# A change to a kernel

A Trainium2 kernel in raw Bass. Each change is traced through the code before it is run; then its result is given, and at the end why.

## The inputs

The reference program's inputs, by name, type and shape:

~~~text
x: float32 [8, 128, 128]
ctx_768: float32 [8, 77, 96]
L0_xattn_q_w: float32 [128, 128]
L0_xattn_q_b: float32 [128]
L0_xattn_kv_w: float32 [96, 256]
L0_xattn_kv_b: float32 [256]
L0_xattn_proj_w: float32 [128, 128]
L0_xattn_proj_b: float32 [128]
L0_ffn_norm_scale: float32 [128]
L0_ffn_wg: float32 [128, 16]
L0_ffn_bg: float32 [16]
L0_ffn_w1: float32 [16, 128, 256]
L0_ffn_b1: float32 [16, 256]
L0_ffn_w2: float32 [16, 128, 128]
L0_ffn_b2: float32 [16, 128]
L1_xattn_Wq: float32 [128, 1024]
L1_xattn_Wk: float32 [96, 1024]
L1_xattn_Wv: float32 [96, 1024]
L1_xattn_Wo: float32 [1024, 128]
L1_xattn_bo: float32 [128]
L1_ffn_Wr: float32 [128, 8]
L1_ffn_br: float32 [8]
L1_ffn_W1: float32 [8, 128, 512]
L1_ffn_b1: float32 [8, 512]
L1_ffn_W2: float32 [8, 512, 128]
L1_ffn_b2: float32 [8, 128]
~~~

## The kernel

This version passes the check below. Parts that the changes do not touch are left out, as marked.

~~~python
from contextlib import ExitStack
import numpy as np
import concourse.bass as bass
from concourse import mybir
ALU = mybir.AluOpType
ACT = mybir.ActivationFunctionType
F32 = mybir.dt.float32
I32 = mybir.dt.int32
U32 = mybir.dt.uint32
AX_X = mybir.AxisListType.X
B = 8
T = 128
D = 128
M = 77
DC = 96
NH = 16
HD = (8, 64)
NG = 4
GH = NH // NG
GM = GH * M
E = (16, 8)
TOPK = (4, 1)
CAND = 8
REGION = CAND + 1
TILES = (48, 16)
FF = (128, 512)
WCOL = (2 * 128 + 128 + 2, 512 + 512 + 4)
EPS = 1e-5
# ... lines 29 to 36 stand in the diff
C_ONE = C_LT + 128
C_IOTA = C_ONE + 128
C_HEAD = C_IOTA + 48
C_RB = C_HEAD + 4
C_PL = C_RB + 16
C_PL_W = 3 + 16
C_NH = C_PL + 2 * C_PL_W
C_ALL = C_NH + 1
def shape_constants():
    c = np.zeros((128, C_ALL), np.float32)
    p = np.arange(128)
    c[:, C_ID:C_ID + 128] = np.eye(128)
    c[:, C_LT:C_LT + 128] = p[:, None] < p[None, :]
    c[:, C_ONE:C_ONE + 128] = 1
    c[:, C_IOTA:C_IOTA + 48] = np.arange(48)
    c[:, C_HEAD:C_HEAD + 4] = (p[:, None] % 32) // 8 == np.arange(4)[None, :]
    c[:, C_RB:C_RB + 16] = np.arange(16) * REGION * 128
    for layer in range(2):
# ... lines 55 to 62 left out
def plan_banks():
    job, count = {}, {}
    def use(bank, *what):
        count[bank] = count.get(bank, 0) + 1
        job[(bank, *what)] = count[bank]
# ... lines 68 to 71 left out
    for n in range(2):
        use(f"S{n}", "xT0", n)
    for n in range(2):
        use(f"S{2 + n}", "q0", n)
    def scores(layer, b):
        for g in range(NG):
            use(f"S{g}", "scores", layer, b, g)
    def attention(layer):
        for b in range(B + 3):
# ... lines 81 to 90 left out
            if b < B:
                use("T0", "pT", layer, b, 0)
            if 0 <= b - 2 < B:
                use("M", "xnT", layer, b - 2)
            if b < B:
                use("T1", "pT", layer, b, 1)
            if 0 <= b - 1 < B:
                use("O" if layer else "M", "proj", layer, b - 1)
            if b < B:
                use("O", "pv", layer, b, 0)
                use("T0", "pT", layer, b, 2)
            if 0 <= b - 2 < B:
                use("M", "logits", layer, b - 2)
            if b < B:
                if layer:
                    use("O", "pv", layer, b, 1)
                use("T1", "pT", layer, b, 3)
            if 0 <= b - 3 < B:
                use("M", "rank", layer, b - 3)
            if b + 1 < B:
                scores(layer, b + 1)
            if layer and b < B:
                use("M", "pv", layer, b, 2)
                use("O", "pv", layer, b, 3)
    def tables(layer):
        use("O", "count", layer)
        use("O", "pos", layer)
        use("O", "table", layer)
        use("M", "start", layer)
        for n in range(2):
            use(f"T{n}", "gT", layer, n)
# ... lines 122 to 130 stand in the diff
        use(f"S{n % 4}", "k1", n)
        if n == 7:
            tables(0)
    loop(0)
    for n in range(16):
        use(f"S{n % 4}", "v1", n)
    use("M", "xT", 0)
    use("M", "q", 0, 0)
    use("M", "q", 0, 1)
    scores(1, 0)
    attention(1)
# ... lines 142 to 148 stand in the diff
    rows = (REGION * E[0] + 1) * 128
    xs_dram = nc.dram_tensor("dispatched", [rows, D], F32, kind="Internal").ap()
    ys_dram = [nc.dram_tensor(f"expert_out{n}", [TILES[n] * 128, D], F32, kind="Internal").ap() for n in range(2)]
    with ExitStack() as ctx:
        def sb(name, shape, dt=F32):
            return ctx.enter_context(nc.sbuf_tensor(name, shape, dt))
        def sem(name):
            return ctx.enter_context(nc.semaphore(name))
        bank = {n: ctx.enter_context(nc.psum_tensor(f"bank_{n}", [128, 512], F32))
                for n in ("S0", "S1", "S2", "S3", "T0", "T1", "O", "M")}
        filled = {n: sem(f"filled_{n}") for n in bank}
        freed = {n: sem(f"freed_{n}") for n in bank}
        C = sb("C", [128, C_ALL])
        ident = C[:, C_ID:C_ID + 128]
        before = C[:, C_LT:C_LT + 128]
        ones = C[:, C_ONE:C_ONE + 128]
# ... lines 165 to 176 left out
        pw_sb = sb("pw_sb", [128, 128])
        pb_sb = sb("pb_sb", [128, 128])
        ns_sb = sb("ns_sb", [128, 128])
        wg_sb = sb("wg_sb", [128, 16])
        bg_sb = sb("bg_sb", [128, 16])
        b20_sb = sb("b20_sb", [16, 128])
        Wq_sb = sb("Wq_sb", [128, 1024])
        Wk_sb = sb("Wk_sb", [DC, 1024])
        Wv_sb = sb("Wv_sb", [DC, 1024])
        Wo_sb = sb("Wo_sb", [128, 8, 128])
        bo_sb = sb("bo_sb", [128, 128])
        Wr_sb = sb("Wr_sb", [128, 8])
        br_sb = sb("br_sb", [128, 8])
        b21_sb = sb("b21_sb", [8, 128])
        wr_l, br_l, b2_l = (wg_sb, Wr_sb), (bg_sb, br_sb), (b20_sb, b21_sb)
        QT0 = sb("QT0", [128, B * T])
# ... lines 193 to 199 stand in the diff
        scratch = sb("scratch", [128, 2 * NG * GM])
        P = scratch[:].rearrange("p (s g c) -> p s g c", s=2, g=NG)
        PT = sb("PT", [M, NG, GH * 128])
        negmax = sb("negmax", [128, NG, GH])
        recip = sb("recip", [128, NG, NH])
        OS = sb("OS", [128, NH * 64])
        OT = sb("OT", [128, 8, 128])
        XNT = sb("XNT", [128, 128])
        zeros = sb("zeros", [128, 128])
        st6 = sb("st6", [128, B, 6])
        mv = sb("mv", [128, B, 2])
        var_eps = sb("var_eps", [128, B])
        rstd = sb("rstd", [128, B])
        rms = sb("rms", [128, B])
        rrms = sb("rrms", [128, B])
        lg = sb("lg", [128, 16])
# ... lines 216 to 223 left out
        mask = sb("mask", [128, B, 16])
        mcum = sb("mcum", [128, B, 16])
        posm = sb("posm", [128, 16])
        prod = sb("prod", [128, 4, 16])
        slot_f = sb("slot_f", [128, B, 4])
        slot_u = sb("slot_u", [128, B, 4], U32)
        gfp = sb("gfp", [128, B, 4, 16])
        gf = sb("gf", [128, B, 16])
        mexp = sb("mexp", [128, 16, CAND])
        act_c = sb("act_c", [128, 1])
        act_bc = sb("act_bc", [128, 128])
        pos_c = sb("pos_c", [128, 1])
        ohj = sb("ohj", [128, 48])
        table = sb("table", [1, 96], I32)
        region_shift = sb("region_shift", [128, 16])
        red = sb("red", [128, B, 4])
# ... lines 240 to 248 stand in the diff
        hs = sb("hs", [128, 8, 128])
        h1 = (ha, hb)
        yo = sb("yo", [128, 8, 128])
        ld_x = [sem(f"ld_x{n}") for n in range(2)]
        ld_a = sem("ld_a")
        ld_b = sem("ld_b")
        ld_c = sem("ld_c")
        dve_step = sem("dve_step")
        pool_step = sem("pool_step")
        ones_v = sem("ones_v")
        zero_set = sem("zero_set")
        zeroed = [sem(f"zeroed{n}") for n in range(REGION)]
        xb_ready = sem("xb_ready")
        ln_stats = sem("ln_stats")
        ln_rstd = sem("ln_rstd")
        xa_ready = sem("xa_ready")
        exp_done = sem("exp_done")
        rt_stats = sem("rt_stats")
        rt_rstd = sem("rt_rstd")
        xn_ready = sem("xn_ready")
        vdif_ready = sem("vdif_ready")
        vexp_ready = sem("vexp_ready")
        mask_ready = sem("mask_ready")
        slot_ready = sem("slot_ready")
        scattered = [sem(f"scattered{n}") for n in range(2)]
        gf_ready = sem("gf_ready")
        mexp_ready = sem("mexp_ready")
        act_ready = sem("act_ready")
        ohj_ready = sem("ohj_ready")
        yslot_ready = sem("yslot_ready")
# ... lines 279 to 287 stand in the diff
        y_out = [[sem(f"y_out{n}_{half}") for half in range(2)] for n in range(2)]
        hu_ready = sem("hu_ready")
        out_done = sem("out_done")
        def J(b, *what):
            return job[(b, *what)]
        def obank(layer, what):
            return "O" if layer else "M"
        def pvbank(layer, g):
            return "M" if layer and g == 2 else "O"
        def pvjob(layer, b, g):
            bk = pvbank(layer, g)
            return bk, J(bk, "pv", layer, b, g if layer else 0)
        S_OFF = (0, B * NG)
# ... lines 301 to 338 stand in the diff
            for u in range(unit):
                engine.dma_start(wbuf[:, unit * q + u, :],
                                 wp[bass.ds(experts[u], 1), :, :].rearrange("e p n -> p (e n)"))\
                    .then_inc(w_in[layer][q], 16)
        block = ctx.enter_context(nc.Block())
        @block.sync
        def _(sp):
            xv = x.rearrange("b t d -> t b d")
            sp.dma_start(X[:, 0:4, :], xv[:, 0:4, :]).then_inc(ld_x[0], 16)
            sp.dma_start(X[:, 4:8, :], xv[:, 4:8, :]).then_inc(ld_x[1], 16)
            sp.dma_start(qw_sb[:], q_w).then_inc(ld_a, 16)
            sp.dma_start(qb_sb[:], q_b).then_inc(ld_a, 16)
            sp.dma_start(pb_sb[:], proj_b.partition_broadcast(128)).then_inc(ld_b, 16)
            sp.dma_start(pw_sb[:], proj_w).then_inc(ld_b, 16)
            sp.dma_start(ns_sb[:], norm_s.partition_broadcast(128)).then_inc(ld_b, 16)
            sp.dma_start(wg_sb[:], wg).then_inc(ld_b, 16)
            sp.dma_start(bg_sb[:], bg.partition_broadcast(128)).then_inc(ld_b, 16)
            sp.dma_start(b20_sb[:], b2_0).then_inc(ld_b, 16)
            sp.wait_ge(zero_set, 1)
            xz = xs_dram[0:REGION * E[0] * 128, :].rearrange("(e r p) d -> r p e d", r=REGION, p=128)
            for r in range(REGION):
                sp.dma_start(xz[r], zeros[:, None, :].to_broadcast([128, E[0], D])).then_inc(zeroed[r], 16)
            sp.dma_start(xs_dram[REGION * E[0] * 128:rows, :], zeros[:, :]).then_inc(zeroed[REGION - 1], 16)
            sp.dma_start(Wk_sb[:], Wk).then_inc(ld_c, 16)
            sp.dma_start(Wv_sb[:], Wv).then_inc(ld_c, 16)
            sp.dma_start(Wq_sb[:], Wq).then_inc(ld_c, 16)
            sp.dma_start(Wo_sb[:], Wo).then_inc(ld_c, 16)
            sp.dma_start(bo_sb[:], bo.partition_broadcast(128)).then_inc(ld_c, 16)
            sp.dma_start(Wr_sb[:], Wr).then_inc(ld_c, 16)
            sp.dma_start(br_sb[:], br.partition_broadcast(128)).then_inc(ld_c, 16)
            sp.dma_start(b21_sb[:], b2_1).then_inc(ld_c, 16)
            for layer in range(2):
                sp.wait_ge(freed["O"], J("O", "table", layer))
                def step(i, p, first, last):
                    if layer == 0 and not last:
# ... lines 374 to 387 stand in the diff
            steps = [0]
            def link(ins):
                steps[0] += 1
                ins.then_inc(pool_step, 1)
# ... lines 392 to 398 stand in the diff
            pool.wait_ge(ld_a, LD_A)
            pool.wait_ge(ln_stats, 1)
            for b in range(B):
                ins = rsqrt_eps(rstd[:, b:b + 1], var_eps[:, b:b + 1], mv[:, b, 1:2], 1)
                ins.then_inc(ln_rstd, 1)
            pool.wait_ge(ld_b, LD_B)
            for b in range(B):
                nc.gpsimd.tensor_tensor(XB[:, b, :], X[:, b, :], pb_sb[:], ALU.add).then_inc(xb_ready, 1)
            def route_rstd(layer, b):
                pool.wait_ge(rt_stats, layer * B + b + 1)
                if layer == 0:
                    link(rsqrt_eps(rstd[:, b:b + 1], var_eps[:, b:b + 1], mv[:, b, 1:2], 1))
                    link(nc.gpsimd.tensor_scalar(rms[:, b:b + 1], mv[:, b, 1:2], rstd[:, b:b + 1], rstd[:, b:b + 1],
                                                 ALU.mult, ALU.mult))
                    rsqrt_eps(rrms[:, b:b + 1], var_eps[:, b:b + 1], rms[:, b:b + 1], 1).then_inc(rt_rstd, 1)
                else:
                    rsqrt_eps(rstd[:, b:b + 1], var_eps[:, b:b + 1], mv[:, b, 1:2], 1).then_inc(rt_rstd, 1)
            def scatter(layer, b):
# ... lines 417 to 419 left out
                for k in range(TOPK[layer]):
                    nc.gpsimd.indirect_dma_start(
                        out=xs_dram, out_offset=bass.IndirectOffsetOnAxis(ap=slot_u[:, b, k:k + 1], axis=0),
                        in_=XN[:, b, :], in_offset=None).then_inc(scattered[layer], 16)
            def gather(layer, b):
                if b >= 2:
                    pool.wait_ge(combined, layer * B + b - 1)
                for k in range(TOPK[layer]):
                    nc.gpsimd.indirect_dma_start(
                        out=G[:, b % 2, k, :], out_offset=None, in_=ys_dram[layer],
                        in_offset=bass.IndirectOffsetOnAxis(ap=yslot[:, b, k:k + 1], axis=0))\
                        .then_inc(gathered[b % 2], 16)
            def ln_pow(b):
                pool.wait_ge(ln_stats, b + 2)
                rsqrt_eps(rstd[:, b:b + 1], var_eps[:, b:b + 1], mv[:, b, 1:2], 1).then_inc(ln_rstd, 1)
            for b in range(B + 3):
                if 0 <= b - 1 < B:
                    route_rstd(0, b - 1)
                if 0 <= b - 3 < B:
# ... lines 439 to 452 stand in the diff
            pool.wait_ge(zeroed[REGION - 1], 32)
# ... lines 454 to 460 stand in the diff
            gather(0, 2)
            ln_pow(1)
            for b in range(B + 3):
                if b + 3 < B:
                    gather(0, b + 3)
                if b + 2 < B:
                    ln_pow(b + 2)
                if 0 <= b - 1 < B:
                    route_rstd(1, b - 1)
                if 0 <= b - 3 < B:
                    scatter(1, b - 3)
            pool.wait_ge(freed["O"], J("O", "table", 1))
            pool.wait_ge(scattered[1], 16 * B * TOPK[1])
# ... lines 474 to 480 stand in the diff
        @block.scalar
        def _(act):
            act.dma_start(C[:], cst).then_inc(ld_a, 16)
            act.dma_start(ctx_sb[:], ctxT).then_inc(ld_a, 16)
            act.dma_start(kvw_sb[:], kv_w).then_inc(ld_a, 16)
            act.dma_start(kvb_sb[:], kv_b).then_inc(ld_a, 16)
            def copy_out(bk, n, dst, src, func=ACT.Copy, **kw):
# ... lines 488 to 494 stand in the diff
                         bank[bk][0:M, :].rearrange("p (b h d) -> p b h d", b=4, h=NH))
            copy_out("S0", J("S0", "xT0", 0), XT0[:, 0:512], bank["S0"][:])
            copy_out("S2", J("S2", "q0", 0), QT0[:, 0:512], bank["S2"][:], ACT.Identity, bias=qb_sb[:, 0:1])
            def exps(layer, b, g):
                act.wait_ge(freed[f"S{g}"], J(f"S{g}", "scores", layer, b, g))
                pg = P[:, b % 2, g, :]
                nc.scalar.activation(pg, pg, ACT.Exp, scale=float(HD[layer]) ** -0.5).then_inc(exp_done, 1)
            def pT_out(layer, b, g):
                if b > 0:
                    bk, n = pvjob(layer, b - 1, g)
                    act.wait_ge(filled[bk], n)
                elif layer:
                    bk, n = pvjob(0, B - 1, g)
                    act.wait_ge(filled[bk], n)
                bk = f"T{g % 2}"
# ... lines 510 to 514 left out
            def q_out(b, n):
                if b >= 2:
                    act.wait_ge(filled["S3"], J("S3", "scores", 1, b - 2, 3))
# ... lines 518 to 560 left out
                        exps(layer, b + 1, 2)
                        exps(layer, b + 1, 3)
            def gT_out(layer):
                for n in range(2):
                    bk = f"T{n}"
                    copy_out(bk, J(bk, "gT", layer, n), gfT[0:E[layer], 512 * n:512 * n + 512],
                             bank[bk][0:E[layer], :])
            attention(0)
            for n in range(16):
                bk = f"S{n % 4}"
                c, half = n // 2, n % 2
                copy_out(bk, J(bk, "k1", n), K1[:, c, 308 * half:308 * half + 308], bank[bk][:, 0:308])
                if n == 7:
                    gT_out(0)
            def expert_steps(layer):
                unit = UNIT[layer]
# ... lines 577 to 615 stand in the diff
                bk = f"S{n % 4}"
                b, half = n // 2, n % 2
                copy_out(bk, J(bk, "v1", n), V1[:, b, 8 * half:8 * half + 8, 0:64],
                         bank[bk][0:M, :].rearrange("p (h d) -> p h d", h=8))
            xT_out(0)
            q_out(0, 0)
            q_out(0, 1)
            attention(1)
            gT_out(1)
            expert_loop(act, expert_steps(1), 1, LAG_Y[1])
            for b in range(B):
                act.wait_ge(combined, B + b + 1)
                act.dma_start(out[b], X[:, b, :]).then_inc(out_done, 16)
        @block.vector
        def _(dve):
            steps = [0]
# ... lines 632 to 654 left out
            dve.wait_ge(filled["S1"], J("S1", "xT0", 1))
            nc.vector.tensor_copy(XT0[:, 512:1024], bank["S1"][:]).then_inc(freed["S1"], 1)
            dve.wait_ge(filled["S3"], J("S3", "q0", 1))
            nc.vector.tensor_scalar(QT0[:, 512:1024], bank["S3"][:], qb_sb[:, 0:1], None, ALU.add)\
                .then_inc(freed["S3"], 1)
            def shift(layer, b, g):
                bk = f"S{g}"
# ... lines 662 to 664 left out
                tb = f"T{g % 2}"
                if b >= 2:
                    dve.wait_ge(filled[tb], J(tb, "pT", layer, b - 2, g))
                elif layer:
                    dve.wait_ge(filled[tb], J(tb, "pT", 0, B - 2 + b, g))
# ... lines 670 to 672 left out
            def pv_out(layer, b, g):
                bk, n = pvjob(layer, b, g)
                d = HD[layer]
                heads = GH if layer else NH
# ... lines 677 to 714 left out
                nc.vector.tensor_tensor(lg[:, 0:e], bank["M"][:, 0:e], br_l[layer][:, 0:e], ALU.add)\
# ... lines 716 to 739 left out
                nc.vector.tensor_tensor(posm[:, 0:e], bank["M"][:, 0:e], C[:, C_RB:C_RB + e], ALU.add)\
# ... lines 741 to 746 left out
            def combine(layer, b):
# ... lines 748 to 750 left out
                per = 16 * k
                total = per * (b // 2 + 1) + (16 * TOPK[0] * (B // 2) if layer else 0)
# ... lines 753 to 798 left out
            def tables(layer):
# ... lines 800 to 802 left out
                nt = TILES[layer]
# ... lines 804 to 812 left out
                dve.wait_ge(filled["O"], J("O", "count", layer))
                nc.vector.tensor_tensor(act_c[0:nc_, :], bank["O"][0:nc_, 0:1], C[0:nc_, o:o + 1], ALU.is_gt)\
                    .then_inc(freed["O"], 1)
                dve.wait_ge(freed["O"], J("O", "count", layer))
# ... lines 817 to 819 left out
                nc.vector.tensor_copy(pos_c[0:nc_, :], bank["O"][0:nc_, 0:1]).then_inc(freed["O"], 1)
# ... lines 821 to 823 left out
                dve.wait_ge(filled["O"], J("O", "table", layer))
                nc.vector.tensor_scalar(table[0:1, 0:nt], bank["O"][0:1, 0:nt], float(REGION * e), None, ALU.add)
                ins = nc.vector.tensor_copy(table[0:1, nt:2 * nt], bank["O"][0:1, nt:2 * nt])
                ins.then_inc(freed["O"], 1)
                dve.wait_ge(freed["O"], J("O", "table", layer))
                dve.wait_ge(filled["M"], J("M", "start", layer))
                nc.vector.tensor_tensor(region_shift[:, 0:e], bank["M"][:, 0:e], C[:, C_RB:C_RB + e], ALU.subtract)\
# ... lines 831 to 845 left out
                for b in range(B):
                    ins = nc.vector.tensor_reduce(gf[:, b, 0:e], gfp[:, b, 0:k, 0:e].rearrange("p k e -> p e k"),
                                                  AX_X, ALU.add)
                ins.then_inc(gf_ready, 1)
            def base(layer):
                if layer == 0:
                    link(nc.vector.tensor_tensor(XR[:], XR[:], XF[:], ALU.add))
                for n in range(2):
                    bk = f"T{n}"
                    dve.wait_ge(filled[bk], J(bk, "b2", layer, n))
                    xr = XR[:, 4 * n:4 * n + 4, :]
                    nc.vector.tensor_tensor(xr, bank[bk][:].rearrange("p (b d) -> p b d", b=4), xr, ALU.add)\
                        .then_inc(freed[bk], 1)
                dve.wait_ge(freed["T1"], J("T1", "b2", layer, 1))
            attention(0)
            tables(0)
# ... lines 862 to 877 stand in the diff
                                                        w0[:, wt, 384:385], LIMIT, ALU.add, ALU.min)
                                ins = nc.vector.tensor_scalar(hb[:, v, :], bank[hbk][:, 256 * u + 128:256 * u + 256],
                                                              w0[:, wt, 385:386], LIMIT + 1.0, ALU.add, ALU.min)
                        else:
                            for c in range(4):
# ... lines 883 to 898 stand in the diff
            dve.wait_ge(ld_c, LD_C)
            combine(0, 0)
            combine(0, 1)
            attn_norm(0)
            attn_norm(1)
            attention(1)
            tables(1)
            base(1)
            expert_loop(dve, expert_steps(1), 1, LAG_H)
            for b in range(B):
                combine(1, b)
        @block.tensor
        def _(pe):
            def use(bk, n):
                if n > 1:
                    pe.wait_ge(freed[bk], n - 1)
# ... lines 915 to 929 left out
            for n in range(2):
                bk = f"S{n}"
                o = use(bk, J(bk, "xT0", n))
                for c in range(4):
                    pe.wait_ge(xa_ready, 4 * n + c + 1)
                    ins = nc.tensor.transpose(o[:, 128 * c:128 * c + 128], XA[:, 4 * n + c, :], ident)
                ins.then_inc(filled[bk], 1)
            for n in range(2):
                bk = f"S{2 + n}"
                o = use(bk, J(bk, "q0", n))
                pe.wait_ge(freed[f"S{n}"], J(f"S{n}", "xT0", n))
                nc.tensor.matmul(o[:], qw_sb[:], XT0[:, 512 * n:512 * n + 512], start=True, stop=True)\
                    .then_inc(filled[bk], 1)
            def scores(layer, b):
                if layer == 0 and b == 0:
                    for n in range(2):
                        pe.wait_ge(freed[f"T{n}"], J(f"T{n}", "k0", n))
                        pe.wait_ge(freed[f"S{2 + n}"], J(f"S{2 + n}", "q0", n))
                for g in range(NG):
                    use(f"S{g}", J(f"S{g}", "scores", layer, b, g))
                if layer == 0:
                    for g in range(NG):
                        r = slice(32 * g, 32 * g + 32)
                        nc.tensor.matmul(bank[f"S{g}"][:, 0:GM], QT0[r, T * b:T * b + T],
                                         KX0[r, :, M * b:M * b + M], start=True, stop=True)\
                            .then_inc(filled[f"S{g}"], 1)
                else:
                    pe.wait_ge(freed["M"], J("M", "q", b, 1))
                    if b == 0:
                        for n in range(4):
                            pe.wait_ge(freed[f"S{n}"], J(f"S{n}", "k1", 12 + n))
                    for h in range(NH):
                        r = slice(64 * (h % 2), 64 * (h % 2) + 64)
                        bk = f"S{2 * (h // 8) + h % 2}"
                        j = (h // 2) % 4
                        ins = nc.tensor.matmul(bank[bk][:, M * j:M * j + M], QT1[r, b % 2, h // 2, :],
                                               K1[r, h // 2, M * b:M * b + M], start=True, stop=True)
                        if j == 3:
                            ins.then_inc(filled[bk], 1)
            def probsT(layer, b, g):
                bk = f"T{g % 2}"
                o = use(bk, J(bk, "pT", layer, b, g))
                pe.wait_ge(exp_done, S_OFF[layer] + NG * b + g + 1)
                for j in range(GH):
                    ins = nc.tensor.transpose(o[0:M, 128 * j:128 * j + 128], P[:, b % 2, g, M * j:M * j + M], ident)
                ins.then_inc(filled[bk], 1)
            def pv(layer, b, g):
                bk, n = pvjob(layer, b, g)
                if layer or g == 0:
                    use(bk, n)
                if layer == 0 and b == 0 and g == 0:
# ... lines 981 to 986 stand in the diff
                pe.wait_ge(freed[tb], J(tb, "pT", layer, b, g))
                d = HD[layer] + 1
                for j in range(GH):
                    h = 8 * (g // 2) + 2 * j + g % 2 if layer else GH * g + j
                    c = j if layer else h
                    v = (V0, V1)[layer]
                    ins = nc.tensor.matmul(bank[bk][:, d * c:d * c + d], PT[:, g, 128 * j:128 * j + 128],
                                           v[:, b, h, :], start=True, stop=True)
                if layer or g == NG - 1:
                    ins.then_inc(filled[bk], 1)
            def outT(layer, b, n):
                bk = obank(layer, "oT")
                o = use(bk, J(bk, "oT", layer, b, n))
                if layer:
                    if n == 0:
                        pe.wait_ge(freed["M"], J("M", "pv", 1, b, 2))
                        pe.wait_ge(freed["O"], J("O", "pv", 1, b, 3))
                    for c in range(4):
                        cc = 4 * n + c
                        ins = nc.tensor.transpose(o[:, 128 * c:128 * c + 128], OS[:, 128 * cc:128 * cc + 128], ident)
                else:
                    pe.wait_ge(freed["O"], J("O", "pv", 0, b, 0))
                    ins = nc.tensor.transpose(o[:, 0:128], OS[:, 0:128], ident)
# ... lines 1010 to 1022 left out
            def xnT(layer, b):
                o = use("M", J("M", "xnT", layer, b))
                pe.wait_ge(xn_ready, layer * B + b + 1)
                nc.tensor.transpose(o[:, 0:128], XN[:, b, :], ident).then_inc(filled["M"], 1)
# ... lines 1027 to 1029 left out
                nc.tensor.matmul(o[:, 0:e], XNT[:], wr_l[layer][:], start=True, stop=True).then_inc(filled["M"], 1)
# ... lines 1031 to 1038 left out
            def xT(b):
                o = use("M", J("M", "xT", b))
                pe.wait_ge(xa_ready, B + b + 1)
                nc.tensor.transpose(o[:, 0:128], XA[:, b, :], ident).then_inc(filled["M"], 1)
# ... lines 1043 to 1082 left out
            def tables(layer):
# ... lines 1084 to 1086 left out
                nt = TILES[layer]
                ps = use("O", J("O", "count", layer))
# ... lines 1089 to 1095 left out
                use("O", J("O", "table", layer))
# ... lines 1097 to 1103 left out
                for m in range(2):
                    ps = use(f"T{m}", J(f"T{m}", "gT", layer, m))
                    pe.wait_ge(gf_ready, layer + 1)
                    for c in range(4):
                        ins = nc.tensor.transpose(ps[0:e, 128 * c:128 * c + 128], gf[:, 4 * m + c, 0:e], ident)
# ... lines 1109 to 1114 left out
                                               b2_l[layer][:], start=True, stop=True)
                    ins.then_inc(filled[f"T{m}"], 1)
            scores(0, 0)
            attention(0)
            pe.wait_ge(ld_c, LD_C)
            for n in range(16):
                bk = f"S{n % 4}"
                c, half = n // 2, n % 2
                o = use(bk, J(bk, "k1", n))
                nc.tensor.matmul(o[:, 0:308], Wk_sb[:, 128 * c:128 * c + 128], ctx_sb[:, 308 * half:308 * half + 308],
                                 start=True, stop=True).then_inc(filled[bk], 1)
                if n == 7:
                    tables(0)
            def expert_steps(layer):
                unit = UNIT[layer]
                def step(i, p, first, last):
# ... lines 1131 to 1143 stand in the diff
                        pe.wait_ge(freed[tb], unit_use(tb, layer, i, d, q))
                        pe.wait_ge(freed[hbk], unit_use(hbk, layer, i, d, q) - 1)
                        pe.wait_ge(w_in[layer][q], 16 * unit * i + 16 * unit * (d + 1))
                        wbuf = (w0, w1)[layer]
                        for c in range(4):
                            u, half = (c // 2, c % 2) if layer == 0 else (0, c)
                            ins = nc.tensor.matmul(bank[hbk][:, 128 * c:128 * c + 128],
# ... lines 1151 to 1165 stand in the diff
                            for c in range(4):
                                ins = nc.tensor.matmul(bank[yb][:, 0:128], h1[q % 2][:, c, :],
                                                       w1[:, q, 512 + 128 * c:640 + 128 * c],
                                                       start=(c == 0), stop=(c == 3))
                        ins.then_inc(filled[yb], 1)
                return step
            expert_loop(pe, expert_steps(0), 0, LAG_Y[0])
            for n in range(16):
                bk = f"S{n % 4}"
                b, half = n // 2, n % 2
                o = use(bk, J(bk, "v1", n))
                nc.tensor.matmul(o[0:M, :], ctx_sb[:, M * b:M * b + M], Wv_sb[:, 512 * half:512 * half + 512],
                                 start=True, stop=True).then_inc(filled[bk], 1)
            xT(0)
            q(0, 0)
            q(0, 1)
# ... lines 1182 to 1184 left out
            expert_loop(pe, expert_steps(1), 1, LAG_Y[1])
# ... lines 1186 to 1188 left out
def kernel(x, ctx_768, L0_xattn_q_w, L0_xattn_q_b, L0_xattn_kv_w, L0_xattn_kv_b, L0_xattn_proj_w, L0_xattn_proj_b,
# ... lines 1190 to 1196 left out
    w1, b1 = a(L0_ffn_w1), a(L0_ffn_b1)
    pack0 = np.concatenate([w1[:, :, 0::2], w1[:, :, 1::2], a(L0_ffn_w2), b1[:, 0::2, None], b1[:, 1::2, None]], axis=2)
# ... lines 1199 to 1225 left out
    arrays = {k: np.ascontiguousarray(v) for k, v in arrays.items()}
    nc = bacc.Bacc("TRN2", target_bir_lowering=False, num_devices=1)
    aps = {k: nc.dram_tensor(f"{k}_dram", v.shape, mybir.dt.from_np(v.dtype), kind="ExternalInput").ap()
           for k, v in arrays.items()}
    out = nc.dram_tensor("out_dram", (B, T, D), F32, kind="ExternalOutput").ap()
    build(nc, out=out, **aps)
    r = run_bass_kernel_spmd(nc, [{f"{k}_dram": v for k, v in arrays.items()}], core_ids=[0])
    return r.results[0]["out_dram"]
~~~

## The check

Each version is built for the chip and then run in the instruction-level simulator with its race detector on. The run must end, and the outputs must be finite and agree with the reference within bounds. A version can fail by a data race, a semaphore race, a deadlock, NaN or inf, wrong values, a read of memory that it has not written, or a refusal by the build. The simulator fills memory that was never written with NaN and refuses most reads of bytes that still belong to an earlier tile.

## Change 1, to the kernel above

~~~diff
--- before.py
+++ after.py
@@ -29,8 +29,10 @@
 LIMIT = 7.0
 ALPHA = 1.702
 UNIT = (2, 1)
-DEPTH = 4
-TURNS = tuple(TILES[n] // (UNIT[n] * DEPTH) for n in range(2))
+DEPTH = (8, 4)
+RING = 4
+TURNS = tuple(TILES[n] // (UNIT[n] * DEPTH[n]) for n in range(2))
+STORES = tuple(DEPTH[n] * TURNS[n] // RING for n in range(2))
 LAG_H, LAG_HS, LAG_Y = 1, 2, (3, 2)
 C_ID = 0
 C_LT = C_ID + 128
@@ -122,9 +124,9 @@
         for n in range(2):
             use(f"T{n}", "b2", layer, n)
     def loop(layer):
-        for bank, per in LOOP_USES.items():
+        for bank, share in LOOP_SHARE.items():
             job[(bank, "loop", layer)] = count[bank]
-            count[bank] += per * TURNS[layer]
+            count[bank] += DEPTH[layer] // share * TURNS[layer]
     scores(0, 0)
     attention(0)
     for n in range(16):
@@ -142,7 +144,7 @@
     tables(1)
     loop(1)
     return job
-LOOP_USES = {"T0": 2, "T1": 2, "S0": 1, "S1": 1, "S2": 1, "S3": 1, "O": 2, "M": 2}
+LOOP_SHARE = {"T0": 2, "T1": 2, "S0": 4, "S1": 4, "S2": 4, "S3": 4, "O": 2, "M": 2}
 def build(nc, x, ctxT, cst, q_w, q_b, kv_w, kv_b, proj_w, proj_b, norm_s, wg, bg, wp0, b2_0,
           Wq, Wk, Wv, Wo, bo, Wr, br, wp1, b2_1, out):
     job = plan_banks()
@@ -193,7 +195,10 @@
         KX0 = sb("KX0", [128, GH, B * M])
         V0 = sb("V0", [M, B, NH, HD[0] + 1])
         K1 = sb("K1", [128, 8, B * M])
-        V1 = sb("V1", [M, B, NH, HD[1] + 1])
+        shared = sb("shared", [128, max([B * NH * (HD[1] + 1)] + [DEPTH[n] * UNIT[n] * WCOL[n] for n in range(2)])])
+        V1 = shared[0:M, 0:B * NH * (HD[1] + 1)].rearrange("p (b h d) -> p b h d", b=B, h=NH)
+        w0 = shared[:, 0:DEPTH[0] * UNIT[0] * WCOL[0]].rearrange("p (u c) -> p u c", c=WCOL[0])
+        w1 = shared[:, 0:DEPTH[1] * UNIT[1] * WCOL[1]].rearrange("p (u c) -> p u c", c=WCOL[1])
         XT1 = sb("XT1", [128, 128])
         QT1 = sb("QT1", [128, 2, 8, 128])
         XT0 = QT1[:, 0, :, :].rearrange("p c t -> p (c t)")
@@ -240,9 +245,6 @@
         yslot = sb("yslot", [128, B, 4], U32)
         gfT = sb("gfT", [16, B * 128])
         G = sb("G", [128, 2, 4, 128])
-        wring = sb("wring", [128, DEPTH * max(UNIT[n] * WCOL[n] for n in range(2))])
-        w0 = wring[:, 0:DEPTH * UNIT[0] * WCOL[0]].rearrange("p (u c) -> p u c", c=WCOL[0])
-        w1 = wring[:, 0:DEPTH * UNIT[1] * WCOL[1]].rearrange("p (u c) -> p u c", c=WCOL[1])
         xin = sb("xin", [128, 8, 128])
         xeT = sb("xeT", [128, 4, 128])
         ha, hb, th, hu = (scratch[:, 512 * n:512 * n + 512].rearrange("p (u t) -> p u t", u=4) for n in range(4))
@@ -279,9 +281,9 @@
         base_ready = sem("base_ready")
         gathered = [sem(f"gathered{n}") for n in range(2)]
         combined = sem("combined")
-        x_in = [[sem(f"x_in{n}_{q}") for q in range(DEPTH)] for n in range(2)]
-        w_in = [[sem(f"w_in{n}_{q}") for q in range(DEPTH)] for n in range(2)]
-        x_odd_in = [sem(f"x_odd_in{q}") for q in range(DEPTH)]
+        x_in = [[sem(f"x_in{n}_{q}") for q in range(RING)] for n in range(2)]
+        w_in = [[sem(f"w_in{n}_{q}") for q in range(DEPTH[n])] for n in range(2)]
+        x_odd_in = [sem(f"x_odd_in{q}") for q in range(RING)]
         bias_up = sem("bias_up")
         th_ready = sem("th_ready")
         hs_ready = sem("hs_ready")
@@ -301,38 +303,41 @@
         def tbank(q):
             return f"T{q % 2}"
         def hbank(q):
-            return f"S{q}"
+            return f"S{q % 4}"
         def ybank(q):
             return ("O", "M")[q % 2]
         def unit_use(bk, layer, i, d, q):
-            per = LOOP_USES[bk]
-            return i * per + (J(bk, "loop", layer) + per * d + (q // 2 if per == 2 else 0) + 1)
+            per = DEPTH[layer] // LOOP_SHARE[bk]
+            return i * per + (J(bk, "loop", layer) + per * d + q // LOOP_SHARE[bk] + 1)
+        def unit_count(layer, i, d, q, ring=1):
+            return i * (DEPTH[layer] // ring) + (DEPTH[layer] * d + q) // ring + 1
         def expert_loop(engine, step, layer, deepest):
-            for p in range(DEPTH):
+            for p in range(DEPTH[layer]):
                 step(0, p, True, False)
             with engine.Fori(1, TURNS[layer]) as i:
-                for p in range(DEPTH):
+                for p in range(DEPTH[layer]):
                     step(i, p, False, False)
             for p in range(deepest):
                 step(TURNS[layer], p, False, True)
-        def at(p, lag, first, last):
-            d, q = (p - lag) // DEPTH, (p - lag) % DEPTH
+        def at(layer, p, lag, first, last):
+            d, q = (p - lag) // DEPTH[layer], (p - lag) % DEPTH[layer]
             if first and d < 0 or last and d >= 0:
                 return None
             return d, q
         def load_tokens(engine, layer, i, p, u, first, signal):
             unit = UNIT[layer]
-            row = engine.value_load(table[0:1, bass.ds((i * DEPTH + p) * unit + u, 1)],
+            row = engine.value_load(table[0:1, bass.ds(i * (DEPTH[layer] * unit) + (p * unit + u), 1)],
                                     min_val=0, max_val=REGION * E[layer])
             row = engine.snap(row * 128)
-            if not first:
-                engine.wait_ge(filled[tbank(p)], unit_use(tbank(p), layer, i, -1, p))
-            engine.dma_start(xin[:, unit * p + u, :], xs_dram[bass.ds(row, 128), :]).then_inc(signal, 16)
+            before_it = at(layer, p, RING, first, False)
+            if before_it:
+                engine.wait_ge(filled[tbank(p)], unit_use(tbank(p), layer, i, *before_it))
+            engine.dma_start(xin[:, unit * (p % RING) + u, :], xs_dram[bass.ds(row, 128), :]).then_inc(signal, 16)
         def load_weights(engine, layer, i, d, q, first):
             unit = UNIT[layer]
             wp, wbuf = ((wp0, w0), (wp1, w1))[layer]
             experts = [engine.value_load(
-                table[0:1, bass.ds(i * (DEPTH * unit) + ((DEPTH * d + q) * unit + u + TILES[layer]), 1)],
+                table[0:1, bass.ds(i * (DEPTH[layer] * unit) + ((DEPTH[layer] * d + q) * unit + u + TILES[layer]), 1)],
                 min_val=0, max_val=E[layer] - 1) for u in range(unit)]
             if not first:
                 engine.wait_ge(filled[ybank(q)], unit_use(ybank(q), layer, i, d - 1, q))
@@ -374,14 +379,14 @@
                         if first and p == 0:
                             sp.wait_ge(scattered[0], 16 * B * TOPK[0])
                             sp.wait_ge(zeroed[REGION - 1], 32)
-                        load_tokens(sp, 0, i, p, 1, first, x_odd_in[p])
-                    where = at(p, 1, first, last)
+                        load_tokens(sp, 0, i, p, 1, first, x_odd_in[p % RING])
+                    where = at(layer, p, 1, first, last)
                     if where:
                         load_weights(sp, layer, i, *where, first)
                 expert_loop(sp, step, layer, 1)
             for n in range(2):
                 for half in range(2):
-                    sp.wait_ge(y_out[n][half], 16 * TURNS[n])
+                    sp.wait_ge(y_out[n][half], 16 * STORES[n])
             sp.wait_ge(out_done, 16 * B)
         @block.gpsimd
         def _(pool):
@@ -392,7 +397,6 @@
                 pool.wait_ge(pool_step, steps[0])
             nc.gpsimd.memset(zeros[:], 0.0).then_inc(zero_set, 1)
             nc.gpsimd.memset(V0[:], 1.0).then_inc(ones_v, 1)
-            nc.gpsimd.memset(V1[:], 1.0).then_inc(ones_v, 1)
             def rsqrt_eps(dst, tmp, src, n):
                 link(nc.gpsimd.tensor_scalar(tmp, src, EPS, None, ALU.add))
                 return nc.gpsimd.tensor_tensor(dst, tmp, C[:, C_NH:C_NH + 1].to_broadcast([128, n]) if n > 1 else C[:, C_NH:C_NH + 1], ALU.pow)
@@ -439,14 +443,14 @@
                     scatter(0, b - 3)
             def expert_steps(layer):
                 def step(i, p, first, last):
-                    where = at(p, 2, first, last)
+                    where = at(layer, p, 2, first, last)
                     if layer == 0 and where:
                         d, q = where
                         pool.wait_ge(w_in[0][q], 32 * i + 32 * (d + 1))
                         nc.gpsimd.tensor_tensor(w0[:, 2 * q:2 * q + 2, 385], w0[:, 2 * q:2 * q + 2, 385],
                                                 ones[:, 0:2], ALU.add).then_inc(bias_up, 1)
                     if not last:
-                        load_tokens(pool, layer, i, p, 0, first, x_in[layer][p])
+                        load_tokens(pool, layer, i, p, 0, first, x_in[layer][p % RING])
                 return step
             pool.wait_ge(freed["O"], J("O", "table", 0))
             pool.wait_ge(scattered[0], 16 * B * TOPK[0])
@@ -454,7 +458,8 @@
             expert_loop(pool, expert_steps(0), 0, 2)
             pool.wait_ge(yslot_ready, 1)
             for half in range(2):
-                pool.wait_ge(y_out[0][half], 16 * TURNS[0])
+                pool.wait_ge(y_out[0][half], 16 * STORES[0])
+            nc.gpsimd.memset(V1[:, :, :, HD[1]:HD[1] + 1], 1.0).then_inc(ones_v, 1)
             gather(0, 0)
             gather(0, 1)
             ln_pow(0)
@@ -474,7 +479,7 @@
             expert_loop(pool, expert_steps(1), 1, 0)
             pool.wait_ge(yslot_ready, 2)
             for half in range(2):
-                pool.wait_ge(y_out[1][half], 16 * TURNS[1])
+                pool.wait_ge(y_out[1][half], 16 * STORES[1])
             pool.wait_ge(combined, B)
             for b in range(B):
                 gather(1, b)
@@ -488,7 +493,7 @@
                 act.wait_ge(filled[bk], n)
                 nc.scalar.activation(dst, src, func, **kw).then_inc(freed[bk], 1)
             act.wait_ge(ld_a, LD_A)
-            act.wait_ge(ones_v, 2)
+            act.wait_ge(ones_v, 1)
             for n in range(2):
                 bk = ("O", "M")[n]
                 copy_out(bk, J(bk, "v0", n), V0[:, 4 * n:4 * n + 4, :, 0:8],
@@ -577,39 +582,41 @@
                 w = 128 * unit
                 def step(i, p, first, last):
                     if not last:
-                        if not first or p >= 2:
-                            d, q = (p - 2) // DEPTH, (p - 2) % DEPTH
-                            act.wait_ge(filled[hbank(q)], unit_use(hbank(q), layer, i, d, q))
+                        two_before = at(layer, p, 2, first, False)
+                        if two_before:
+                            hbk = hbank(two_before[1])
+                            act.wait_ge(filled[hbk], unit_use(hbk, layer, i, *two_before))
                         tb = tbank(p)
                         act.wait_ge(filled[tb], unit_use(tb, layer, i, 0, p))
                         x0 = unit * (p % 2)
                         nc.scalar.activation(xeT[:, x0:x0 + unit, :],
                                              bank[tb][:, 0:w].rearrange("p (u t) -> p u t", u=unit), ACT.Copy)\
                             .then_inc(freed[tb], 1)
-                    where = at(p, LAG_H, first, last)
+                    where = at(layer, p, LAG_H, first, last)
                     if layer == 0 and where:
                         d, q = where
                         s2 = slice(2 * (q % 2), 2 * (q % 2) + 2)
                         act.wait_ge(freed[hbank(q)], unit_use(hbank(q), 0, i, d, q))
                         nc.scalar.activation(th[:, s2, :], ha[:, s2, :], ACT.Tanh, scale=ALPHA / 2)\
                             .then_inc(th_ready, 1)
-                    where = at(p, LAG_Y[layer], first, last)
+                    where = at(layer, p, LAG_Y[layer], first, last)
                     if where:
                         d, q = where
-                        yb, half = ybank(q), q // 2
-                        if q % 2 == 0 and not first:
-                            act.wait_ge(y_out[layer][half], 16 * i + 16 * d)
+                        yb, r = ybank(q), q % RING
+                        half = r // 2
                         act.wait_ge(filled[yb], unit_use(yb, layer, i, d, q))
-                        nc.scalar.activation(yo[:, unit * q:unit * q + unit, :],
+                        nc.scalar.activation(yo[:, unit * r:unit * r + unit, :],
                                              bank[yb][:, 0:w].rearrange("p (u t) -> p u t", u=unit),
                                              ACT.Copy, scale=(0.5, 1.0)[layer]).then_inc(freed[yb], 1)
                         if q % 2 == 1:
-                            for r in (q - 1, q):
-                                act.wait_ge(freed[ybank(r)], unit_use(ybank(r), layer, i, d, r))
+                            for written in (q - 1, q):
+                                act.wait_ge(freed[ybank(written)], unit_use(ybank(written), layer, i, d, written))
                             act.dma_start(
-                                ys_dram[layer][bass.ds(i * (4 * w) + (4 * d + 2 * half) * w, 2 * w), :]
+                                ys_dram[layer][bass.ds(i * (DEPTH[layer] * w) + (DEPTH[layer] * d + q - 1) * w, 2 * w), :]
                                 .rearrange("(u p) d -> p u d", p=128),
                                 yo[:, 2 * half * unit:2 * (half + 1) * unit, :]).then_inc(y_out[layer][half], 16)
+                            if not (last and q + 1 >= DEPTH[layer]) and not (first and q + 1 < RING):
+                                act.wait_ge(y_out[layer][1 - half], 16 * unit_count(layer, i, d, q + 1, RING) - 16)
                 return step
             expert_loop(act, expert_steps(0), 0, LAG_Y[0])
             for n in range(16):
@@ -862,16 +869,16 @@
             base(0)
             def expert_steps(layer):
                 def step(i, p, first, last):
-                    where = at(p, LAG_H, first, last)
+                    where = at(layer, p, LAG_H, first, last)
                     if where:
                         d, q = where
                         hbk = hbank(q)
                         n = unit_use(hbk, layer, i, d, q)
                         dve.wait_ge(filled[hbk], n)
                         if layer == 0:
-                            dve.wait_ge(bias_up, DEPTH * i + DEPTH * d + q + 1)
+                            dve.wait_ge(bias_up, unit_count(0, i, d, q))
                             if not first or p > LAG_HS:
-                                dve.wait_ge(hs_ready, DEPTH * i + DEPTH * d + q - 1)
+                                dve.wait_ge(hs_ready, unit_count(0, i, d, q) - 2)
                             for u in range(2):
                                 v, wt = 2 * (q % 2) + u, 2 * q + u
                                 nc.vector.tensor_scalar(ha[:, v, :], bank[hbk][:, 256 * u:256 * u + 128],
@@ -883,16 +890,17 @@
                                 ins = nc.vector.tensor_scalar(h1[q % 2][:, c, :], bank[hbk][:, 128 * c:128 * c + 128],
                                                               w1[:, q, 1024 + c:1025 + c], 0.0, ALU.add, ALU.max)
                         ins.then_inc(freed[hbk], 1)
-                    where = at(p, LAG_HS, first, last)
+                    where = at(layer, p, LAG_HS, first, last)
                     if layer == 0 and where:
                         d, q = where
                         s2 = slice(2 * (q % 2), 2 * (q % 2) + 2)
-                        number = DEPTH * i + DEPTH * d + q + 1
+                        number = unit_count(0, i, d, q)
+                        r = q % RING
                         dve.wait_ge(th_ready, number)
                         nc.vector.scalar_tensor_tensor(hu[:, s2, :], th[:, s2, :], 1.0, ha[:, s2, :],
                                                        ALU.add, ALU.mult).then_inc(hu_ready, 1)
                         dve.wait_ge(hu_ready, number)
-                        nc.vector.scalar_tensor_tensor(hs[:, 2 * q:2 * q + 2, :], hb[:, s2, :], 1.0 - LIMIT,
+                        nc.vector.scalar_tensor_tensor(hs[:, 2 * r:2 * r + 2, :], hb[:, s2, :], 1.0 - LIMIT,
                                                        hu[:, s2, :], ALU.max, ALU.mult).then_inc(hs_ready, 1)
                 return step
             expert_loop(dve, expert_steps(0), 0, LAG_HS)
@@ -981,6 +989,7 @@
                     for m in range(2):
                         pe.wait_ge(freed[("O", "M")[m]], J(("O", "M")[m], "v0", m))
                 if layer == 1 and b == 0 and g == 0:
+                    pe.wait_ge(ones_v, 2)
                     for m in range(4):
                         pe.wait_ge(freed[f"S{m}"], J(f"S{m}", "v1", 12 + m))
                 tb = f"T{g % 2}"
@@ -1131,13 +1140,14 @@
                     if not last:
                         tb = tbank(p)
                         pe.wait_ge(freed[tb], unit_use(tb, layer, i, 0, p) - 1)
-                        pe.wait_ge(x_in[layer][p], 16 * i + 16)
+                        r = p % RING
+                        pe.wait_ge(x_in[layer][r], 16 * unit_count(layer, i, 0, p, RING))
                         if layer == 0:
-                            pe.wait_ge(x_odd_in[p], 16 * i + 16)
+                            pe.wait_ge(x_odd_in[r], 16 * unit_count(layer, i, 0, p, RING))
                         for u in range(unit):
-                            ins = nc.tensor.transpose(bank[tb][:, 128 * u:128 * u + 128], xin[:, unit * p + u, :], ident)
+                            ins = nc.tensor.transpose(bank[tb][:, 128 * u:128 * u + 128], xin[:, unit * r + u, :], ident)
                         ins.then_inc(filled[tb], 1)
-                    where = at(p, LAG_H, first, last)
+                    where = at(layer, p, LAG_H, first, last)
                     if where:
                         d, q = where
                         tb, hbk = tbank(q), hbank(q)
@@ -1151,15 +1161,15 @@
                                                    wbuf[:, unit * q + u, 128 * half:128 * half + 128],
                                                    xeT[:, unit * (q % 2) + u, :], start=True, stop=True)
                         ins.then_inc(filled[hbk], 1)
-                    where = at(p, LAG_Y[layer], first, last)
+                    where = at(layer, p, LAG_Y[layer], first, last)
                     if where:
                         d, q = where
                         yb = ybank(q)
                         pe.wait_ge(freed[yb], unit_use(yb, layer, i, d, q) - 1)
                         if layer == 0:
-                            pe.wait_ge(hs_ready, DEPTH * i + DEPTH * d + q + 1)
+                            pe.wait_ge(hs_ready, unit_count(0, i, d, q))
                             for u in range(2):
-                                ins = nc.tensor.matmul(bank[yb][:, 128 * u:128 * u + 128], hs[:, 2 * q + u, :],
+                                ins = nc.tensor.matmul(bank[yb][:, 128 * u:128 * u + 128], hs[:, 2 * (q % RING) + u, :],
                                                        w0[:, 2 * q + u, 256:384], start=True, stop=True)
                         else:
                             pe.wait_ge(freed[hbank(q)], unit_use(hbank(q), 1, i, d, q))
~~~

### Trace

1. The hunks, in order.
 - Constants: DEPTH becomes (8, 4). RING = 4, TURNS = (48/16, 16/4) = (3, 4), STORES = (8·3//4, 4·4//4) = (6, 4).
 - plan_banks: LOOP_SHARE replaces LOOP_USES.
 - Buffers: `shared` holds V1, w0 and w1; `wring` goes.
 - Semaphores: x_in and x_odd_in have RING entries, w_in has DEPTH[n].
 - Helpers: hbank, unit_use, unit_count, expert_loop, at, load_tokens, load_weights.
 - sync: x_odd_in index, `at`, the STORES waits.
 - gpsimd: the early V1 memset goes; a memset of V1's column 64 comes after the y_out waits; `at`, x_in index.
 - scalar: ones_v wait 2 becomes 1; yo ring, y_out wait, store rows.
 - vector: counts, hs slot. tensor: ones_v wait, x_in counts, hs slot.

2. Bank counts. T0 in layer 0: `DEPTH[layer] // share * TURNS[layer]` = 8//2·3 = 12, and 24 units over two T banks give 12. S: 2·3 = 6, and 24/4 = 6. O and M: 12 each. Layer 1: T 8, S 4, O/M 8, for 16 units. In unit_use, q=6, d=-1, i=1 on S2: 2 + (J - 2 + 1 + 1) = J+2, the second use of S2 in turn 0. Correct, and the later "v1" jobs start from the right count.

3. Space and views. V1 needs 8·16·65 = 8320 words, w0 16·386 = 6176, w1 4·1028 = 4112. `shared` is 8320 words, the old V1 size, so the 16448 bytes of wring are saved. w0 slots reach 2·7+1 = 15 of 16, w1 slots reach 3.

4. Can V1 be written while w0 is in use? The scalar copies wait for filled[S*] of "v1", which the PE raises after its whole layer 0 loop; the skill's TensorE page says matmuls complete in program order. The other w0 accesses come before the last y matmul: DMA through `w_in`, the Pool add through `bias_up`, the Vector bias reads through `hs_ready`. The new memset follows `pool.wait_ge(y_out[0][half], 16 * STORES[0])`. Half 0 is stored at q=1 and q=5, half 1 at q=3 and q=7, two each per turn, six in all: 96. Those last stores need the last y matmuls, so all w0 accesses are behind it.

5. Are memset and copies in conflict? The copies write columns 0:64 and the memset writes 64:65, disjoint bytes. A detector using bounding ranges would already object to the passing kernel: Pool writes `w0[:, 2 * q:2 * q + 2, 385]`, whose span covers weights that the PE reads without waiting for bias_up. GpSimd writes SBUF here, with a pattern of partition, b, h and one element.

6. Who writes V1 before the first read? `pe.wait_ge(ones_v, 2)` and the four freed S waits at "v1" 12+m precede the first layer 1 pv. The freed counts cover all 16 copies, since each bank's copies run in order on the scalar engine. The value 2 can only come from the late memset, since V0's gives the first. Scalar's `ones_v, 1` needs V0 only. Does PE waiting on Pool close a cycle? Pool waits for y_out and yslot_ready, neither of which needs layer 1 attention. No cycle there.

7. Can w1 loads land on V1 while pv still reads it? SP waits for `freed["O"]` at "table" 1. The parts of the PE's attention and its call of tables(1) are partly omitted, but the bank plan puts O's "count", "pos", "table" of layer 1 after every pv use on O, and M's pv job for b=7 sits inside attention(1), before tables(1). Vector frees the table only after the PE fills it, so V1 readers are finished.

8. xin ring. Slot is `unit * (p % RING) + u`. First trip, p=4: `at(layer, p, RING, first, False)` gives (0, 0), wait T0 at J+1, the transpose of unit 0. p=7 gives unit 3 on T1. Turn 1, p=0: (-1, 4), wait 4 + J - 4 + 2 + 1 = J+3, T0's third use, unit 4. PE waits x_in at 16·unit_count: i=0, p=4 gives 2, i=1, p=0 gives 2+0+1 = 3, the third load of slot 0. Each new load follows a transpose that followed the earlier full count, so no two loads share the semaphore in flight.

9. Weight slots. q=0, i=1, d=0: wait ybank(0) at 4 + J - 4 + 0 + 1 = J+1, unit 0's y. q=7 first loads at i=1, p=0, d=-1: 4 + J - 8 + 3 + 1 = J, already reached since the loop starts after those jobs. w_in takes 32 per turn in layer 0 and the PE asks for 32·(turn+1). Table index on the tail, i=3, q=7, u=1: 48 + (-2+1+48) = 95 of 96.

10. yo ring. After a store at odd q, scalar waits for the other half before unit q+1 writes it. Layer 0: q=1 skipped; q=3 gives unit_count(...,4,4) = 2, wait y_out[0] ≥ 16, the store of units 0–1. i=1, q=5, d=-1: 2 + (-2//4) + 1 = 2, so half 1 ≥ 16, units 2–3. q=7, d=-1: 2+0+1 = 3, half 0 ≥ 32. Tail i=3, q=5: 6-1+1 = 6, half 1 ≥ 80, five stores before unit 22. q=7 in the tail skips. Layer 1: i=1, p=1, q=3 waits half 0 ≥ 16; p=3, q=1 waits half 1 ≥ 16. Each wait is on a store already issued, and one store per half is in flight. Rows: `i * (DEPTH[layer] * w) + (DEPTH[layer] * d + q - 1) * w` ends at 22·256 + 512 = 6144 rows, the exact size.

11. hs ring of four. hs of unit n overwrites n-4. It needs filled[hbank] of n, issued by the PE at step n+1, after y of n-4 at step n-1. Closed by PE order. th and ha in two slots: `unit_count(0, i, d, q) - 2` equals the old number, waiting for hs of n-2.

12. Deadlock over steps: SP step p waits for the transpose of p-4, then for y of p-9 before weights p-1. PE does those at steps p-4 and p-6, needing weights p-5 and p-7 at most. Pool step p needs w_in of p-2, from SP step p-1. None of these waits points forward.

13. Remaining uncertainty: the loop body doubles, so more registers are taken on SP and Pool; the allocator's limit is not visible, and each row and expert value dies at its DMA. The four more semaphores are few against the 256 on the core, of which some are reserved. Riskiest access is V1's ones column over w0's bytes, closed by the y_out waits at 16·STORES[0] and by `pe.wait_ge(ones_v, 2)`. No fault was found, and the forecast is a pass.

Verdict before the run: it passes the check (chance of passing: 88 in 100).

### Result

The version passed the check.

## Why change 1 passed

A near version failed with a data race:

~~~text
RaceCondition: Single-core race (core 0)
WRITE(shared) without proper synchronization with prior op READ(shared) which is PE instruction #537, but this WRITE is only synchronized with PE instructions through #536.
Prior Instruction I-5565 :  PE Matmult wait:S[w_in0_2]>=R[PE_tmp_5522] out=[dt.float32@bank_S2_set:[[512, 128], [1, 128]]] in=[dt.float32@xeT_set:[[512, 128], [1, 128]], dt.float32@shared_set+1544:[[8320, 128], [1, 128]]] start_tensor_calc=True stop_tensor_calc=True tile_size=(128, 128) tile_position=(0, 0) 
Current Instruction I-1760 :  PL Memset wait:S[y_out0_1]>=48 out=[dt.float32@shared_set+64:[[8320, 77], [65, 128]]] mode=Const constant=1065353216  update:S[ones_v]++1
~~~

From that version to this one:

~~~diff
--- before.py
+++ after.py
@@ -33,4 +33,5 @@
 RING = 4
 TURNS = tuple(TILES[n] // (UNIT[n] * DEPTH[n]) for n in range(2))
+STORES = tuple(DEPTH[n] * TURNS[n] // RING for n in range(2))
 LAG_H, LAG_HS, LAG_Y = 1, 2, (3, 2)
 C_ID = 0
@@ -386,5 +387,5 @@
             for n in range(2):
                 for half in range(2):
-                    sp.wait_ge(y_out[n][half], 16 * TURNS[n])
+                    sp.wait_ge(y_out[n][half], 16 * STORES[n])
             sp.wait_ge(out_done, 16 * B)
         @block.gpsimd
@@ -458,5 +459,5 @@
             pool.wait_ge(yslot_ready, 1)
             for half in range(2):
-                pool.wait_ge(y_out[0][half], 16 * TURNS[0])
+                pool.wait_ge(y_out[0][half], 16 * STORES[0])
             nc.gpsimd.memset(V1[:, :, :, HD[1]:HD[1] + 1], 1.0).then_inc(ones_v, 1)
             gather(0, 0)
@@ -479,5 +480,5 @@
             pool.wait_ge(yslot_ready, 2)
             for half in range(2):
-                pool.wait_ge(y_out[1][half], 16 * TURNS[1])
+                pool.wait_ge(y_out[1][half], 16 * STORES[1])
             pool.wait_ge(combined, B)
             for b in range(B):
@@ -604,6 +605,4 @@
                         yb, r = ybank(q), q % RING
                         half = r // 2
-                        if q % 2 == 0 and at(layer, p, LAG_Y[layer] + RING, first, last and q >= DEPTH[layer]):
-                            act.wait_ge(y_out[layer][half], 16 * unit_count(layer, i, d, q, RING) - 16)
                         act.wait_ge(filled[yb], unit_use(yb, layer, i, d, q))
                         nc.scalar.activation(yo[:, unit * r:unit * r + unit, :],
@@ -617,4 +616,6 @@
                                 .rearrange("(u p) d -> p u d", p=128),
                                 yo[:, 2 * half * unit:2 * (half + 1) * unit, :]).then_inc(y_out[layer][half], 16)
+                            if not (last and q + 1 >= DEPTH[layer]) and not (first and q + 1 < RING):
+                                act.wait_ge(y_out[layer][1 - half], 16 * unit_count(layer, i, d, q + 1, RING) - 16)
                 return step
             expert_loop(act, expert_steps(0), 0, LAG_Y[0])
~~~

The change lays V1 over w0 in `shared`, so the new memset `V1[:, :, :, HD[1]:HD[1] + 1]` writes bytes that layer 0's matmuls read as weights. Only Pool's wait orders it: `pool.wait_ge(y_out[0][half], 16 * STORES[0])`. TURNS[0] is 48/16 = 3, but each turn of eight units over RING = 4 stores each half twice, so a half gets 6 stores and ends at 96. STORES[0] is 8·3//4 = 6. The last stores need the last y matmuls; by the Trainium skill's TensorE page matmuls complete in program order, so every earlier weight read is behind them.

The near version waited for 16·TURNS[0] = 48. Its message prints the memset with `S[y_out0_1]>=48`: the third store of half 1, units 10 and 11 of 24. The unordered reader is a PE matmul at `shared_set+1544`, which is 4·386, slot 4 of w0 for q = 2, into bank S2; likely a hidden matmul of unit 18 in the last turn. The deciding rule comes from the code and the message: for this reuse, the final count must reach the last store. Before the change depth and ring were both 4, so TURNS was the right count, and V1 had its own buffer, set to ones at the start.

On a chip. No chip run of this version is shown, and a pass in the simulator leaves that open.

The trace in hindsight. The forecast was right. Step 4 decided it: two stores per half in each turn, six in all, 96, which puts the memset behind the last y matmuls. The near version's 48 shows that this count carries the ordering. Recounting units, ring slots, weight slots, table indices and store rows gives the printed numbers. Step 7 rested partly on left-out PE lines, and step 13 guessed about registers; the pass settles the build doubt, and in the simulator the order of w1 loads after the V1 reads. Step 5's question about interleaved columns also ended without a report.

To carry over. When a ring's depth is separated from the loop's depth, recount how often each completion semaphore is raised per turn, and recheck every final wait on it, above all one that guards reuse of a shared buffer.
